# A change to a kernel

A Trainium2 kernel in raw Bass. Each change is traced through the code before it is run; then its result is given, and at the end why.

## The inputs

From the reference program:

~~~python
kernel_name = 'mk_audio_tower_d2_tok_aud1d512_r4_7bc3e2'
~~~

The reference program's inputs, by name, type and shape:

~~~text
x: float32 [64, 5000]
L0_tok_weight: float32 [16, 5000, 128]
L0_tok_bias: float32 [16, 128]
L0_tok_mask: float32 [5000, 128]
L0_attn_Wq: float32 [128, 512]
L0_attn_Wkv: float32 [128, 1024]
L0_attn_Wo: float32 [512, 128]
L0_attn_mu: float32 [2, 8, 64]
L0_attn_gamma: float32 [128]
L0_attn_beta: float32 [128]
L0_ffn_gate_w: float32 [64, 128]
L0_ffn_w1: float32 [64, 128, 128]
L0_ffn_w3: float32 [64, 128, 128]
L0_ffn_w2: float32 [64, 128, 128]
L0_ffn_sw1: float32 [128, 352]
L0_ffn_sw3: float32 [128, 352]
L0_ffn_sw2: float32 [352, 128]
L1_attn_ln1_g: float32 [128]
L1_attn_ln1_b: float32 [128]
L1_attn_Wq: float32 [128, 128]
L1_attn_bq: float32 [128]
L1_attn_Wk: float32 [128, 128]
L1_attn_bk: float32 [128]
L1_attn_Wv: float32 [128, 128]
L1_attn_bv: float32 [128]
L1_attn_Wo: float32 [128, 128]
L1_attn_bo: float32 [128]
L1_attn_ln2_g: float32 [128]
L1_attn_ln2_b: float32 [128]
L1_attn_W1: float32 [128, 512]
L1_attn_b1: float32 [512]
L1_attn_W2: float32 [512, 128]
L1_attn_b2: float32 [128]
L1_ffn_gate_w: float32 [8, 128]
L1_ffn_w1: float32 [8, 512, 128]
L1_ffn_w2: float32 [8, 128, 512]
L1_ffn_w3: float32 [8, 512, 128]
L1_ffn_sw1: float32 [512, 128]
L1_ffn_sw2: float32 [128, 512]
~~~

## The kernel

This version passes the check below. Parts that the changes do not touch are left out, as marked.

~~~python
from contextlib import ExitStack
import concourse.bass as bass
from concourse import mybir
F32 = mybir.dt.float32
F32R = mybir.dt.float32r
U32 = mybir.dt.uint32
ALU = mybir.AluOpType
ACT = mybir.ActivationFunctionType
AX = mybir.AxisListType
P = 128
S, B, D = 64, 16, 128
NT = S * B // P
ROWS = S * B
G = 5000
GT = G // P
GR = G - GT * P
NHEAD, DH = 8, 64
NC = NHEAD * DH // P
SCALE = DH ** -0.5
E0, K0 = 64, 8
SLOTS = 4
IS_CHUNKS = 3
H1, DH1 = 8, 16
FF = 512
E1, I1 = 8, 512
C1 = I1 // P
EPS = 1e-5
DEN_MIN = 1e-6
TOKW = B * D + S + D
RING = 6
FEW = P * 3
def audio_tower(nc, a, out):
    ctx = ExitStack()
    with ctx:
        def sb(name, shape, dt=F32):
            return ctx.enter_context(nc.sbuf_tensor(name, shape, dt))
        def sem(name):
            return ctx.enter_context(nc.semaphore(name))
        bank = [ctx.enter_context(nc.psum_tensor(f"bank{i}", [P, 512], F32)) for i in range(8)]
        comb_rows0 = nc.dram_tensor("comb_rows0", [E0, ROWS], F32).ap()
        comb_rows1 = nc.dram_tensor("comb_rows1", [E1 * C1, ROWS], F32).ap()
        ident = sb("ident", [P, P])
        headones = sb("headones", [P, P])
# ... lines 44 to 47 left out
        wq = sb("wq", [P, NHEAD * DH])
        wkv = sb("wkv", [P, 2 * NHEAD * DH])
        wo = sb("wo", [P, NC, D])
        mu = sb("mu", [P, 2, NC])
# ... lines 52 to 66 left out
        H = sb("H", [P, NT, D])
        Y = sb("Y", [P, NT, D])
        XN = sb("XN", [P, NT, D])
        stats = sb("stats", [P, NT, 6])
        mv = sb("mv", [P, NT, 2])
        var_eps = sb("var_eps", [P, NT])
        neg_half = sb("neg_half", [P, NT])
        rstd = sb("rstd", [P, NT])
        over = ring[:].rearrange("p j n -> p (j n)")
        FT = over[:, 0:4 * ROWS].rearrange("p (f r) -> p f r", r=ROWS)
        eq = over[:, 4 * ROWS:6 * ROWS].rearrange("p (j r) -> p j r", r=ROWS)
        rq = over[:, 6 * ROWS:8 * ROWS].rearrange("p (j r) -> p j r", r=ROWS)
        QT = over[:, 8 * ROWS:9 * ROWS]
        KT = over[:, 9 * ROWS:10 * ROWS]
        HT = over[:, 10 * ROWS:11 * ROWS]
        HN = over[:, 11 * ROWS:12 * ROWS].rearrange("p (t d) -> p t d", d=D)
        X1 = over[:, 12 * ROWS:13 * ROWS].rearrange("p (t d) -> p t d", d=D)
        xs = [sb(f"xs{u}", [P, D]) for u in range(2)]
        hT = [sb(f"hT{u}", [P, P]) for u in range(2)]
        qc = [sb(f"qc{u}", [P, 2, NC, P]) for u in range(2)]
        qsq = [sb(f"qsq{u}", [P, 2, NC, P]) for u in range(2)]
        km2 = [sb(f"km2{u}", [P, NC, P]) for u in range(2)]
        ksq = [sb(f"ksq{u}", [P, NC, P]) for u in range(2)]
        vt = [sb(f"vt{u}", [P, NHEAD * DH]) for u in range(2)]
        z1 = [sb(f"z1{u}", [P, NHEAD, S]) for u in range(2)]
        sc = [sb(f"sc{u}", [P, NHEAD, S]) for u in range(2)]
        pT = [sb(f"pT{u}", [P, NC, P]) for u in range(2)]
        vecT = [sb(f"vecT{u}", [P, NC, 2, S]) for u in range(2)]
        rmin = [sb(f"rmin{u}", [P, NHEAD]) for u in range(2)]
        rsum = [sb(f"rsum{u}", [P, NHEAD]) for u in range(2)]
        XT = sb("XT", [P, ROWS])
# ... lines 98 to 118 left out
        VA = sb("VA", [P, NT, H1, DH1 + 1])
        qbd = [qc[u][:].rearrange("p a c r -> p (a c) r") for u in range(2)]
        am = [qsq[u][:].rearrange("p a c r -> p (a c) r") for u in range(2)]
        den = sb("den", [P, NT, H1])
        rden = sb("rden", [P, NT, H1])
        AO = XN
        onescol = sb("onescol", [P, S])
        bias0, bias1 = (qc[u][0:1, :, :, :].rearrange("p a c r -> p (a c r)") for u in range(2))
# ... lines 127 to 143 left out
        N_FIRST = 3
        N_CONSTS = 16 * (len(consts) - N_FIRST)
        names = """first_loaded const_loaded tail_loaded tok_masked tok_used tok_done h0_ready fill_done
# ... lines 147 to 159 left out
        WS = W1 + E1 * C1
        WEND = WS + C1
        def wait(eng, name, value):
            if not isinstance(value, int) or value > 0:
                eng.wait_ge(s[name], value)
        def pairs(eng, body, n):
            body(0)
            with eng.Fori(1, n) as i:
                body(i)
        def chunks(eng, body, layer):
            first, end = ((0, W1), (W1, WEND))[layer]
            loop0 = -(-(first + IS_CHUNKS + 1) // SLOTS)
            loop1 = (W1 if layer == 0 else WS) // SLOTS
            for w in range(first, SLOTS * loop0):
                body(w, w // SLOTS, w % SLOTS, min(w - first, 2))
            with eng.Fori(loop0, loop1) as i:
                for u in range(SLOTS):
                    body(SLOTS * i + u, i, u, 2)
            for w in range(SLOTS * loop1, end):
                body(w, w // SLOTS, w % SLOTS, 2)
        def is_last(w):
            return isinstance(w, int) and w + 1 in (W1, WEND)
        def is_gelu(w):
            return isinstance(w, int) and w >= WS
# ... lines 184 to 231 left out
        def _(act):
            for n, (dst, src) in enumerate(consts):
                act.dma_start(dst, src).then_inc(s["first_loaded" if n < N_FIRST else "const_loaded"], 16)
            act.wait_ge(s["tok_done"], 1)
            for h in range(2):
                nc.scalar.copy(H[:, 4 * h:4 * h + 4, :], bank[h][:].rearrange("p (t d) -> p t d", d=D)
                               ).then_inc(s["h0_ready"], 1)
            def in_front(i, u):
                t = 2 * i + u
                act.wait_ge(s["xT_done"], t + 1)
                wait(act, "v_done", t - 1)
                nc.scalar.copy(hT[u][:], bank[0][:, 0:P]).then_inc(s["hT_ready"], 1)
                act.wait_ge(s["k_done"], t + 1)
                wait(act, "x_done", 2 * (t - 1))
                kp = bank[2][:].rearrange("p (c r) -> p c r", c=NC)
                nc.scalar.mul(km2[u][:], kp, -2.0).then_inc(s["k_read"], 1)
                nc.scalar.activation(ksq[u][:], kp, ACT.Square).then_inc(s["k_read"], 1)
                act.wait_ge(s["v_done"], t + 1)
                wait(act, "pv_done", t - 1)
                nc.scalar.copy(vt[u][:], bank[3][:]).then_inc(s["v_read"], 1)
            def distance1(i, u):
                t = 2 * i + u
                act.wait_ge(s["x_done"], 2 * t + 2)
                wait(act, "m_done", t - 1)
                nc.scalar.mul(z1[u][:], bank[5][:].rearrange("p (n j) -> p n j", j=S), 1.5 * SCALE
                              ).then_inc(s["z1_read"], 1)
            def prob(i, u):
                t = 2 * i + u
                act.wait_ge(s["e_ready"], t + 1)
                nc.scalar.activation(sc[u][:], sc[u][:], ACT.Exp, scale=-1.0).then_inc(s["p_exp"], 1)
            def mix(i, u):
                t = 2 * i + u
                act.wait_ge(s["pT_done"], t + 1)
                wait(act, "pv_done", t - 1)
                nc.scalar.copy(pT[u][:], bank[6][:].rearrange("p (c r) -> p c r", c=NC)).then_inc(s["pT_ready"], 1)
                act.wait_ge(s["pv_done"], t + 1)
                wait(act, "wo_done", t - 1)
                nc.scalar.copy(vecT[u][:, :, 0, :], bank[6][:, 0:NC * S].rearrange("p (c i) -> p c i", c=NC)
                               ).then_inc(s["vec0_ready"], 1)
            def attention(i):
                in_front(i, 0)
                distance1(i, 0)
                in_front(i, 1)
                prob(i, 0)
                distance1(i, 1)
                prob(i, 1)
                mix(i, 0)
                mix(i, 1)
            pairs(act, attention, NT // 2)
# ... lines 281 to 294 left out
            def w13_high(w, i, u):
                act.wait_ge(s[f"few_loaded{u}"], 16 * (i + 1))
                wait(act, "h_done", 2 * (w - 1))
                wait(act, "w13l_ready", w - 1)
                nc.scalar.copy(fewh13[u % 2][:], few[u][:, 0:2 * P]).then_inc(s["w13h_ready"], 1)
# ... lines 300 to 303 left out
            def activate(n, m, gelu):
                act.wait_ge(s["h_done" if gelu else "h1_done"], n + 1)
                wait(act, "gated_ready", n - 1)
                nc.scalar.activation(act_s[m % 2][:], bank[m % 2][:], ACT.Gelu if gelu else ACT.Silu
                                     ).then_inc(s["act_ready"], 1)
            def hidden_high(n, m):
                act.wait_ge(s["hid_ready"], n + 1)
                wait(act, "y_done", n - 3)
                nc.scalar.copy(hidh[m % 4][:], hid[m % 2][:]).then_inc(s["hidh_ready"], 1)
            def chunk(w, i, u, age):
                n = 2 * w
                activate(n, 2 * u, is_gelu(w))
                if age:
                    hidden_high(n - 1, 2 * u - 1)
                if not is_last(w):
                    w13_high(w + 1, i + (u + 1) // SLOTS, (u + 1) % SLOTS)
                activate(n + 1, 2 * u + 1, is_gelu(w))
                hidden_high(n, 2 * u)
                w2_high(w, u)
                if is_last(w):
                    hidden_high(n + 1, 2 * u + 1)
            copy_transposed(0, XT_half)
            x_high(0, 0)
            act.wait_ge(s["logits_done"], 1)
            nc.scalar.copy(lg[:], bank[2][:].rearrange("p (t e) -> p t e", e=E0)).then_inc(s["logits_copied"], 1)
            for h in range(2):
                act.wait_ge(s["ht_done"], h + 1)
# ... lines 331 to 366 left out
        def _(pool):
            pool.memset(neg_half[:], -0.5).then_inc(s["fill_done"], 1)
            def root(k):
                pool.wait_ge(s["var_ready"], k)
                pool.wait_ge(s["fill_done"], 1)
                pool.tensor_tensor(rstd[:], var_eps[:], neg_half[:], ALU.pow).then_inc(s["rstd_ready"], 1)
            def q_squares(i, u):
                t = 2 * i + u
                pool.wait_ge(s["q_read"], t + 1)
                wait(pool, "x_done", 2 * (t - 1))
                pool.tensor_tensor(qsq[u][:], qc[u][:], qc[u][:], ALU.mult).then_inc(s["qsq_ready"], 1)
            def attention(i):
                q_squares(i, 0)
                q_squares(i, 1)
            def chunk(w, i, u, age):
                pool.wait_ge(s[f"row_loaded{u}"], 16 * (i + 1))
                for h in range(2):
                    n = 2 * w + h
                    pool.wait_ge(s["act_ready"], n + 1)
                    wait(pool, "hid_ready", n - 1)
                    pool.tensor_tensor(act_g[h][:], act_s[h][:], comb_b[u][:, 512 * h:512 * h + 512], ALU.mult
                                       ).then_inc(s["gated_ready"], 1)
            root(1)
            pairs(pool, attention, NT // 2)
# ... lines 391 to 395 left out
            for T in range(NT):
                pool.wait_ge(s["qk_ready"], 4)
                wait(pool, "at_done", 2 * (T - 1))
                pool.tensor_tensor(qbd[T % 2], QT[:, P * T:P * T + P].unsqueeze(1).broadcast_to([P, H1, P]),
                                   headmask[:].unsqueeze(2).broadcast_to([P, H1, P]), ALU.mult
# ... lines 401 to 405 left out
        def _(dve):
# ... lines 407 to 413 left out
                def link(self, ins):
                    self(ins)
                    self.sync()
            chain = Chain()
            def stats_of(src, k):
                for T in range(NT):
                    chain(dve.bn_stats(stats[:, T, :], src[:, T, :]))
                chain.sync()
                for T in range(NT):
                    chain(dve.bn_aggr(mv[:, T, :], stats[:, T, :]))
                chain.sync()
                dve.tensor_scalar(var_eps[:], mv[:, :, 1], EPS, None, ALU.add).then_inc(s["var_ready"], 1)
                dve.wait_ge(s["rstd_ready"], k)
            def normalised(dst, src, signal=None):
                for T in range(NT):
                    ins = dve.tensor_scalar(dst[:, T, :], src[:, T, :], mv[:, T, 0:1], rstd[:, T:T + 1],
                                            ALU.subtract, ALU.mult)
                    if signal and T == NT - 1:
                        ins.then_inc(s[signal], 1)
                    else:
                        chain(ins)
                if not signal:
                    chain.sync()
            def vec(n):
                return rowvec[:, n, :].unsqueeze(1).broadcast_to([P, NT, D])
            def mask(rows, slot_ap):
                w = slot_ap[:, 0:B * D].rearrange("p (b d) -> p b d", d=D)
                m = slot_ap[:, B * D + S:].unsqueeze(1).broadcast_to([rows, B, D])
                dve.tensor_tensor(w, w, m, ALU.mult).then_inc(s["tok_masked"], 1)
            dve.memset(onescol[:], 1.0).then_inc(s["dve_step"], 1)
            dve.memset(VA[:].rearrange("p t h d -> p (t h d)"), 1.0).then_inc(s["dve_step"], 1)
            chain.n = 2
            with dve.Fori(0, GT // RING) as r:
# ... lines 447 to 449 left out
            for j in range(GT % RING):
                dve.wait_ge(tok_loaded[j], 16 * (GT // RING + 1))
                mask(P, ring[:, j, :])
            dve.wait_ge(s["tail_loaded"], 16)
            mask(GR, tail)
            dve.wait_ge(s["h0_ready"], 2)
            stats_of(H, 1)
            dve.wait_ge(s["const_loaded"], N_CONSTS)
            def normed(i, u):
                t = 2 * i + u
                wait(dve, "y_ready", t - 1)
                wait(dve, "xT_done", t - 1)
                dve.tensor_scalar(xs[u][:], H[:, bass.ds(t, 1), :].rearrange("p a d -> p (a d)"),
                                  mv[:, bass.ds(t, 1), 0:1].rearrange("p a d -> p (a d)"), rstd[:, bass.ds(t, 1)],
                                  ALU.subtract, ALU.mult).then_inc(s["xs_ready"], 1)
            def queries(i, u):
                t = 2 * i + u
                dve.wait_ge(s["q_done"], t + 1)
                wait(dve, "x_done", 2 * (t - 1))
                wait(dve, "qsq_ready", t - 1)
                for c in range(2):
                    ins = dve.tensor_tensor(qc[u][:, c, :, :], bank[1][:].rearrange("p (c r) -> p c r", c=NC),
                                            mu[:, c, :].unsqueeze(2).broadcast_to([P, NC, P]), ALU.add)
                ins.then_inc(s["q_read"], 1)
            def nearer(i, u):
                t = 2 * i + u
                dve.wait_ge(s["z1_read"], t + 1)
                wait(dve, "pT_done", t - 1)
                dve.scalar_tensor_tensor(out=sc[u][:], in0=bank[4][:].rearrange("p (n j) -> p n j", j=S),
                                         scalar=0.5 * SCALE, in1=z1[u][:], op0=ALU.mult, op1=ALU.min
                                         ).then_inc(s["m_done"], 1)
            def shifted(i, u):
                t = 2 * i + u
                dve.wait_ge(s["m_done"], t + 1)
                chain.link(dve.tensor_reduce(rmin[u][:], sc[u][:], AX.X, ALU.min))
                chain.link(dve.tensor_scalar(rmin[u][:], rmin[u][:], 0.0, None, ALU.max))
                dve.scalar_tensor_tensor(out=sc[u][:], in0=sc[u][:], scalar=0.0,
                                         in1=rmin[u][:].unsqueeze(2).broadcast_to([P, 2 * NC, S]),
                                         op0=ALU.max, op1=ALU.subtract).then_inc(s["e_ready"], 1)
            def probs(i, u):
                t = 2 * i + u
                dve.wait_ge(s["p_exp"], t + 1)
                chain.link(dve.tensor_reduce(rsum[u][:], sc[u][:], AX.X, ALU.add))
                chain.link(dve.reciprocal(rsum[u][:], rsum[u][:]))
                dve.tensor_tensor(sc[u][:], sc[u][:], rsum[u][:].unsqueeze(2).broadcast_to([P, 2 * NC, S]),
                                  ALU.mult).then_inc(s["p_ready"], 1)
            def mixed(i, u):
                t = 2 * i + u
                dve.wait_ge(s["pv_done"], t + 1)
                wait(dve, "wo_done", t - 1)
                dve.tensor_copy(vecT[u][:, :, 1, :], bank[7][:, 0:NC * S].rearrange("p (c i) -> p c i", c=NC)
                                ).then_inc(s["vec1_ready"], 1)
                dve.wait_ge(s["wo_done"], t + 1)
                dve.tensor_tensor(Y[:, bass.ds(t, 1), :].rearrange("p a d -> p (a d)"), bank[0][:, P:2 * P],
                                  xs[u][:], ALU.add).then_inc(s["y_ready"], 1)
            STEPS = 8
            before = chain.n
            def attention(i):
                chain.base, chain.n = before + STEPS * i, 0
                normed(i, 0)
                queries(i, 0)
                normed(i, 1)
                nearer(i, 0)
                queries(i, 1)
                shifted(i, 0)
                nearer(i, 1)
                probs(i, 0)
                shifted(i, 1)
                probs(i, 1)
                mixed(i, 0)
                mixed(i, 1)
                assert chain.n == STEPS
            pairs(dve, attention, NT // 2)
            chain.base, chain.n = 0, before + STEPS * NT // 2
            dve.wait_ge(s["y_ready"], NT)
            stats_of(Y, 2)
            normalised(XN, Y)
# ... lines 527 to 541 left out
            TAKEN = -3.0e38
# ... lines 543 to 552 left out
            def w13_low(w, u):
                dve.wait_ge(s["w13h_ready"], w + 1)
                dve.tensor_tensor(fewl13[u % 2][:], few[u][:, 0:2 * P], fewh13[u % 2][:].bitcast(F32), ALU.subtract
                                  ).then_inc(s["w13l_ready"], 1)
# ... lines 557 to 560 left out
            def hidden(n, m, gelu):
                dve.wait_ge(s["gated_ready"], n + 1)
                dve.wait_ge(s["h_done"], n + 1)
                wait(dve, "hidh_ready", n - 1)
                wait(dve, "hidl_ready", n - 1)
                if gelu:
                    dve.tensor_copy(hid[m % 2][:], act_g[m % 2][:]).then_inc(s["hid_ready"], 1)
                else:
                    dve.tensor_tensor(hid[m % 2][:], bank[2 + m % 2][:], act_g[m % 2][:], ALU.mult
                                      ).then_inc(s["hid_ready"], 1)
            def hidden_low(n, m):
                dve.wait_ge(s["hidh_ready"], n + 1)
                dve.tensor_tensor(hidl[m % 4][:], hid[m % 2][:], hidh[m % 4][:].bitcast(F32), ALU.subtract
                                  ).then_inc(s["hidl_ready"], 1)
            def chunk(w, i, u, age):
                n = 2 * w
                hidden(n, 2 * u, is_gelu(w))
                if age:
                    hidden_low(n - 1, 2 * u - 1)
                if not is_last(w):
                    w13_low(w + 1, (u + 1) % SLOTS)
                hidden(n + 1, 2 * u + 1, is_gelu(w))
                hidden_low(n, 2 * u)
                w2_low(w, u)
                if is_last(w):
                    hidden_low(n + 1, 2 * u + 1)
# ... lines 587 to 671 left out
        def _(pe):
# ... lines 673 to 675 left out
            def tile_products(src, signal, stop=False):
                for h in range(2):
                    for b2 in range(2):
                        mm = tok_product(src, h, b2, start=False, stop=stop)
                mm.then_inc(s[signal], 1)
# ... lines 681 to 685 left out
            with pe.Fori(0, GT // RING) as r:
                for j in range(RING):
                    pe.wait_ge(s["tok_masked"], RING * r + j + 1)
                    tile_products(ring[:, j, :], "tok_used")
            for j in range(GT % RING):
                pe.wait_ge(s["tok_masked"], GT // RING * RING + j + 1)
                tile_products(ring[:, j, :], "tok_used")
            pe.wait_ge(s["tok_masked"], GT + 1)
            tile_products(tail, "tok_done", stop=True)
            def project(i, u):
                t = 2 * i + u
                pe.wait_ge(s["xs_ready"], t + 1)
                wait(pe, "hT_ready", t)
                pe.transpose(bank[0][:, 0:P], xs[u][:], ident[:]).then_inc(s["xT_done"], 1)
                pe.wait_ge(s["hT_ready"], t + 1)
                wait(pe, "q_read", t)
                for c in range(NC):
                    mm = pe.matmul(bank[1][:, P * c:P * c + P], wq[:, P * c:P * c + P], hT[u][:], start=True, stop=True)
                mm.then_inc(s["q_done"], 1)
                wait(pe, "k_read", 2 * t)
                for c in range(NC):
                    mm = pe.matmul(bank[2][:, P * c:P * c + P], wkv[:, P * c:P * c + P], hT[u][:], start=True, stop=True)
                mm.then_inc(s["k_done"], 1)
                wait(pe, "v_read", t)
                pe.matmul(bank[3][:], hT[u][:], wkv[:, NHEAD * DH:], start=True, stop=True).then_inc(s["v_done"], 1)
            def wait_apart():
                pe.wait_ge(s["const_loaded"], N_CONSTS)
            def distances(i, u):
                t = 2 * i + u
                pe.wait_ge(s["k_read"], 2 * t + 2)
                wait(pe, "m_done", t)
                wait(pe, "z1_read", t)
                for m in range(2):
                    pe.matmul(bank[4 + m][:], headones[:], ksq[u][:].rearrange("p c r -> p (c r)"),
                              start=True, stop=True)
                wait_apart()
                pe.wait_ge(s["q_read"], t + 1)
                def blocks(m, left, right):
                    for c in range(NC):
                        for b2 in range(2):
                            for n2 in range(2):
                                rows = slice(S * n2, S * n2 + S)
                                mm = pe.matmul(bank[4 + m][rows, S * (2 * c + b2):S * (2 * c + b2) + S],
                                               left(rows, c, b2), right(rows, c, b2), start=False,
                                               stop=True,
                                               skip_group_check=True)
                    return mm
                for m in range(2):
                    blocks(m, lambda r, c, b2: qc[u][r, m, c, S * b2:S * b2 + S],
                           lambda r, c, b2: km2[u][r, c, S * b2:S * b2 + S])
                wait_apart()
                pe.wait_ge(s["qsq_ready"], t + 1)
                for m in range(2):
                    blocks(m, lambda r, c, b2: qsq[u][r, m, c, S * b2:S * b2 + S],
                           lambda r, c, b2: onescol[r, :]).then_inc(s["x_done"], 1)
            def mix(i, u):
                t = 2 * i + u
                pe.wait_ge(s["p_ready"], t + 1)
                wait(pe, "vec0_ready", t)
                for c in range(NC):
                    mm = pe.transpose(bank[6][:, P * c:P * c + P], sc[u][:, 2 * c:2 * c + 2, :].rearrange(
                        "p n j -> p (n j)"), ident[:])
                mm.then_inc(s["pT_done"], 1)
                wait_apart()
                pe.wait_ge(s["pT_ready"], t + 1)
                pe.wait_ge(s["v_read"], t + 1)
                wait(pe, "vec1_ready", t)
                for c in range(NC):
                    for n2 in range(2):
                        for b2 in range(2):
                            rows = slice(S * b2, S * b2 + S)
                            mm = pe.matmul(bank[6 + b2][S * n2:S * n2 + S, S * c:S * c + S],
                                           vt[u][rows, DH * (2 * c + n2):DH * (2 * c + n2) + DH],
                                           pT[u][rows, c, S * n2:S * n2 + S], start=True, stop=True)
                mm.then_inc(s["pv_done"], 1)
                pe.wait_ge(s["vec0_ready"], t + 1)
                pe.wait_ge(s["vec1_ready"], t + 1)
                wait(pe, "y_ready", t)
                for c in range(NC):
                    mm = pe.matmul(bank[0][:, P:2 * P], vecT[u][:, c, :, :].rearrange("p b i -> p (b i)"), wo[:, c, :],
                                   start=(c == 0), stop=(c == NC - 1))
                mm.then_inc(s["wo_done"], 1)
            def attention(i):
                project(i, 0)
                distances(i, 0)
                project(i, 1)
                distances(i, 1)
                mix(i, 0)
                mix(i, 1)
            pe.wait_ge(s["dve_step"], 2)
            pe.wait_ge(s["const_loaded"], N_CONSTS)
            pairs(pe, attention, NT // 2)
            def transposed(src_tile, first_bank, signal):
# ... lines 779 to 907 left out
def kernel(**inputs):
# ... lines 909 to 921 left out
    arrays["iota8"] = np.tile(np.arange(E1, dtype=np.float32), (P, 1))
# ... lines 923 to 936 left out
    IS = x["L0_ffn_sw1"].shape[1]
# ... lines 938 to 957 left out
    a = {n: nc.dram_tensor(f"in_{n}", v.shape, F32, kind="ExternalInput").ap() for n, v in arrays.items()}
    out = nc.dram_tensor("out_0", (S, B, D), F32, kind="ExternalOutput").ap()
# ... lines 960 to 963 left out
~~~

## The check

Each version is built for the chip and then run in the instruction-level simulator with its race detector on. The run must end, and the outputs must be finite and agree with the reference within bounds. A version can fail by a data race, a semaphore race, a deadlock, NaN or inf, wrong values, a read of memory that it has not written, or a refusal by the build. The simulator fills memory that was never written with NaN and refuses most reads of bytes that still belong to an earlier tile.

## Change 1, to the kernel above

~~~diff
--- before.py
+++ after.py
@@ -83,9 +83,8 @@
         X1 = over[:, 12 * ROWS:13 * ROWS].rearrange("p (t d) -> p t d", d=D)
         xs = [sb(f"xs{u}", [P, D]) for u in range(2)]
         hT = [sb(f"hT{u}", [P, P]) for u in range(2)]
-        qc = [sb(f"qc{u}", [P, 2, NC, P]) for u in range(2)]
-        qsq = [sb(f"qsq{u}", [P, 2, NC, P]) for u in range(2)]
-        km2 = [sb(f"km2{u}", [P, NC, P]) for u in range(2)]
+        LQ = [[sb(f"LQ{u}{n2}", [P, 2, NC, P]) for n2 in range(2)] for u in range(2)]
+        RK = [[sb(f"RK{u}{n2}", [P, NC, P]) for n2 in range(2)] for u in range(2)]
         ksq = [sb(f"ksq{u}", [P, NC, P]) for u in range(2)]
         vt = [sb(f"vt{u}", [P, NHEAD * DH]) for u in range(2)]
         z1 = [sb(f"z1{u}", [P, NHEAD, S]) for u in range(2)]
@@ -117,13 +116,12 @@
         rs8 = sb("rs8", [P, NT])
         HN2 = HN
         VA = sb("VA", [P, NT, H1, DH1 + 1])
-        qbd = [qc[u][:].rearrange("p a c r -> p (a c) r") for u in range(2)]
-        am = [qsq[u][:].rearrange("p a c r -> p (a c) r") for u in range(2)]
+        qbd = [LQ[u][0][:].rearrange("p a c r -> p (a c) r") for u in range(2)]
+        am = [LQ[u][1][:].rearrange("p a c r -> p (a c) r") for u in range(2)]
         den = sb("den", [P, NT, H1])
         rden = sb("rden", [P, NT, H1])
         AO = XN
-        onescol = sb("onescol", [P, S])
-        bias0, bias1 = (qc[u][0:1, :, :, :].rearrange("p a c r -> p (a c r)") for u in range(2))
+        bias0, bias1 = (LQ[u][0][0:1, :, :, :].rearrange("p a c r -> p (a c r)") for u in range(2))
         consts = [
             (onesrow[:], a["onesrow"]),
             (bias0, a["tok_bias_row"][:, 0:B * D // 2]), (bias1, a["tok_bias_row"][:, B * D // 2:]),
@@ -143,7 +141,7 @@
             ["L0_attn_gamma", "L0_attn_beta", "L1_attn_ln1_g", "L1_attn_ln1_b", "L1_attn_ln2_g", "L1_attn_ln2_b"])]
         N_FIRST = 3
         N_CONSTS = 16 * (len(consts) - N_FIRST)
-        names = """first_loaded const_loaded tail_loaded tok_masked tok_used tok_done h0_ready fill_done
+        names = """first_loaded const_loaded tail_loaded tok_masked tok_used tok_done h0_ready fill_done ones_filled xn_ready
             var_ready rstd_ready dve_step
             xs_ready xT_done hT_ready q_done q_read k_done k_read v_done v_read qsq_ready x_done
             z1_read m_done e_ready p_exp p_ready pT_done pT_ready pv_done vec0_ready vec1_ready wo_done y_ready
@@ -162,10 +160,16 @@
         def wait(eng, name, value):
             if not isinstance(value, int) or value > 0:
                 eng.wait_ge(s[name], value)
-        def pairs(eng, body, n):
-            body(0)
-            with eng.Fori(1, n) as i:
-                body(i)
+        def steps(eng, step):
+            def peeled(t):
+                step(t, t % 2, lambda d: 0 <= t + d < NT)
+            for t in range(-2, 2):
+                peeled(t)
+            with eng.Fori(1, NT // 2 - 1) as i:
+                for u in range(2):
+                    step(2 * i + u, u, lambda d: True)
+            for t in range(NT - 2, NT + 1):
+                peeled(t)
         def chunks(eng, body, layer):
             first, end = ((0, W1), (W1, WEND))[layer]
             loop0 = -(-(first + IS_CHUNKS + 1) // SLOTS)
@@ -236,48 +240,49 @@
             for h in range(2):
                 nc.scalar.copy(H[:, 4 * h:4 * h + 4, :], bank[h][:].rearrange("p (t d) -> p t d", d=D)
                                ).then_inc(s["h0_ready"], 1)
-            def in_front(i, u):
-                t = 2 * i + u
-                act.wait_ge(s["xT_done"], t + 1)
-                wait(act, "v_done", t - 1)
-                nc.scalar.copy(hT[u][:], bank[0][:, 0:P]).then_inc(s["hT_ready"], 1)
-                act.wait_ge(s["k_done"], t + 1)
-                wait(act, "x_done", 2 * (t - 1))
-                kp = bank[2][:].rearrange("p (c r) -> p c r", c=NC)
-                nc.scalar.mul(km2[u][:], kp, -2.0).then_inc(s["k_read"], 1)
-                nc.scalar.activation(ksq[u][:], kp, ACT.Square).then_inc(s["k_read"], 1)
-                act.wait_ge(s["v_done"], t + 1)
-                wait(act, "pv_done", t - 1)
-                nc.scalar.copy(vt[u][:], bank[3][:]).then_inc(s["v_read"], 1)
-            def distance1(i, u):
-                t = 2 * i + u
-                act.wait_ge(s["x_done"], 2 * t + 2)
-                wait(act, "m_done", t - 1)
-                nc.scalar.mul(z1[u][:], bank[5][:].rearrange("p (n j) -> p n j", j=S), 1.5 * SCALE
-                              ).then_inc(s["z1_read"], 1)
-            def prob(i, u):
-                t = 2 * i + u
-                act.wait_ge(s["e_ready"], t + 1)
-                nc.scalar.activation(sc[u][:], sc[u][:], ACT.Exp, scale=-1.0).then_inc(s["p_exp"], 1)
-            def mix(i, u):
-                t = 2 * i + u
-                act.wait_ge(s["pT_done"], t + 1)
-                wait(act, "pv_done", t - 1)
-                nc.scalar.copy(pT[u][:], bank[6][:].rearrange("p (c r) -> p c r", c=NC)).then_inc(s["pT_ready"], 1)
-                act.wait_ge(s["pv_done"], t + 1)
-                wait(act, "wo_done", t - 1)
-                nc.scalar.copy(vecT[u][:, :, 0, :], bank[6][:, 0:NC * S].rearrange("p (c i) -> p c i", c=NC)
-                               ).then_inc(s["vec0_ready"], 1)
-            def attention(i):
-                in_front(i, 0)
-                distance1(i, 0)
-                in_front(i, 1)
-                prob(i, 0)
-                distance1(i, 1)
-                prob(i, 1)
-                mix(i, 0)
-                mix(i, 1)
-            pairs(act, attention, NT // 2)
+            def attention(t, u, has):
+                v = 1 - u
+                if has(1):
+                    act.wait_ge(s["k_done"], t + 2)
+                    wait(act, "x_done", 2 * t)
+                    for n2 in range(2):
+                        rows = slice(S * n2, S * n2 + S)
+                        nc.scalar.mul(RK[v][n2][rows, :, :], bank[2][rows, :].rearrange("p (c r) -> p c r", c=NC), -2.0
+                                      ).then_inc(s["k_read"], 1)
+                    nc.scalar.activation(ksq[v][:], bank[2][:].rearrange("p (c r) -> p c r", c=NC), ACT.Square
+                                         ).then_inc(s["k_read"], 1)
+                if has(-1):
+                    act.wait_ge(s["pT_done"], t)
+                    wait(act, "pv_done", t - 2)
+                    nc.scalar.copy(pT[v][:], bank[6][:].rearrange("p (c r) -> p c r", c=NC)).then_inc(s["pT_ready"], 1)
+                if has(1):
+                    act.wait_ge(s["q_read"], 4 * t + 8)
+                    for n2 in range(2):
+                        rows, other = slice(S * n2, S * n2 + S), slice(S * (1 - n2), S * (1 - n2) + S)
+                        nc.scalar.activation(LQ[v][n2][other, :, :, :], LQ[v][n2][rows, :, :, :], ACT.Square
+                                             ).then_inc(s["qsq_ready"], 1)
+                if has(0):
+                    act.wait_ge(s["x_done"], 2 * t + 2)
+                    wait(act, "m_done", t - 1)
+                    nc.scalar.mul(z1[u][:], bank[5][:].rearrange("p (n j) -> p n j", j=S), 1.5 * SCALE
+                                  ).then_inc(s["z1_read"], 1)
+                if has(-1):
+                    act.wait_ge(s["pv_done"], t)
+                    wait(act, "wo_done", t - 2)
+                    nc.scalar.copy(vecT[v][:, :, 0, :], bank[6][:, 0:NC * S].rearrange("p (c i) -> p c i", c=NC)
+                                   ).then_inc(s["vec0_ready"], 1)
+                if has(1):
+                    act.wait_ge(s["v_done"], t + 2)
+                    wait(act, "pv_done", t)
+                    nc.scalar.copy(vt[v][:], bank[3][:]).then_inc(s["v_read"], 1)
+                if has(2):
+                    act.wait_ge(s["xT_done"], t + 3)
+                    wait(act, "v_done", t + 1)
+                    nc.scalar.copy(hT[u][:], bank[0][:, 0:P]).then_inc(s["hT_ready"], 1)
+                if has(0):
+                    act.wait_ge(s["e_ready"], t + 1)
+                    nc.scalar.activation(sc[u][:], sc[u][:], ACT.Exp, scale=-1.0).then_inc(s["p_exp"], 1)
+            steps(act, attention)
             def copy_transposed(n, dst):
                 for h in range(2):
                     act.wait_ge(s["tr_done"], 2 * n + h + 1)
@@ -312,11 +317,11 @@
                 nc.scalar.copy(hidh[m % 4][:], hid[m % 2][:]).then_inc(s["hidh_ready"], 1)
             def chunk(w, i, u, age):
                 n = 2 * w
+                if not is_last(w):
+                    w13_high(w + 1, i + (u + 1) // SLOTS, (u + 1) % SLOTS)
                 activate(n, 2 * u, is_gelu(w))
                 if age:
                     hidden_high(n - 1, 2 * u - 1)
-                if not is_last(w):
-                    w13_high(w + 1, i + (u + 1) // SLOTS, (u + 1) % SLOTS)
                 activate(n + 1, 2 * u + 1, is_gelu(w))
                 hidden_high(n, 2 * u)
                 w2_high(w, u)
@@ -370,14 +375,11 @@
                 pool.wait_ge(s["var_ready"], k)
                 pool.wait_ge(s["fill_done"], 1)
                 pool.tensor_tensor(rstd[:], var_eps[:], neg_half[:], ALU.pow).then_inc(s["rstd_ready"], 1)
-            def q_squares(i, u):
-                t = 2 * i + u
-                pool.wait_ge(s["q_read"], t + 1)
-                wait(pool, "x_done", 2 * (t - 1))
-                pool.tensor_tensor(qsq[u][:], qc[u][:], qc[u][:], ALU.mult).then_inc(s["qsq_ready"], 1)
-            def attention(i):
-                q_squares(i, 0)
-                q_squares(i, 1)
+            def attention(t, u, has):
+                if has(2):
+                    wait(pool, "xT_done", t + 1)
+                    pool.tensor_copy(xs[u][:], XN[:, bass.ds(t + 2, 1), :].rearrange("p a d -> p (a d)")
+                                     ).then_inc(s["xs_ready"], 1)
             def chunk(w, i, u, age):
                 pool.wait_ge(s[f"row_loaded{u}"], 16 * (i + 1))
                 for h in range(2):
@@ -387,7 +389,8 @@
                     pool.tensor_tensor(act_g[h][:], act_s[h][:], comb_b[u][:, 512 * h:512 * h + 512], ALU.mult
                                        ).then_inc(s["gated_ready"], 1)
             root(1)
-            pairs(pool, attention, NT // 2)
+            pool.wait_ge(s["xn_ready"], 1)
+            steps(pool, attention)
             root(2)
             root(3)
             chunks(pool, chunk, 0)
@@ -440,9 +443,12 @@
                 w = slot_ap[:, 0:B * D].rearrange("p (b d) -> p b d", d=D)
                 m = slot_ap[:, B * D + S:].unsqueeze(1).broadcast_to([rows, B, D])
                 dve.tensor_tensor(w, w, m, ALU.mult).then_inc(s["tok_masked"], 1)
-            dve.memset(onescol[:], 1.0).then_inc(s["dve_step"], 1)
             dve.memset(VA[:].rearrange("p t h d -> p (t h d)"), 1.0).then_inc(s["dve_step"], 1)
-            chain.n = 2
+            chain.n = 1
+            for u in range(2):
+                for n2 in range(2):
+                    other = slice(S * (1 - n2), S * (1 - n2) + S)
+                    dve.memset(RK[u][n2][other, :, :], 1.0).then_inc(s["ones_filled"], 1)
             with dve.Fori(0, GT // RING) as r:
                 for j in range(RING):
                     dve.wait_ge(tok_loaded[j], 16 * (r + 1))
@@ -454,73 +460,54 @@
             mask(GR, tail)
             dve.wait_ge(s["h0_ready"], 2)
             stats_of(H, 1)
+            normalised(XN, H, "xn_ready")
             dve.wait_ge(s["const_loaded"], N_CONSTS)
-            def normed(i, u):
-                t = 2 * i + u
-                wait(dve, "y_ready", t - 1)
-                wait(dve, "xT_done", t - 1)
-                dve.tensor_scalar(xs[u][:], H[:, bass.ds(t, 1), :].rearrange("p a d -> p (a d)"),
-                                  mv[:, bass.ds(t, 1), 0:1].rearrange("p a d -> p (a d)"), rstd[:, bass.ds(t, 1)],
-                                  ALU.subtract, ALU.mult).then_inc(s["xs_ready"], 1)
-            def queries(i, u):
-                t = 2 * i + u
-                dve.wait_ge(s["q_done"], t + 1)
-                wait(dve, "x_done", 2 * (t - 1))
-                wait(dve, "qsq_ready", t - 1)
-                for c in range(2):
-                    ins = dve.tensor_tensor(qc[u][:, c, :, :], bank[1][:].rearrange("p (c r) -> p c r", c=NC),
-                                            mu[:, c, :].unsqueeze(2).broadcast_to([P, NC, P]), ALU.add)
-                ins.then_inc(s["q_read"], 1)
-            def nearer(i, u):
-                t = 2 * i + u
-                dve.wait_ge(s["z1_read"], t + 1)
-                wait(dve, "pT_done", t - 1)
-                dve.scalar_tensor_tensor(out=sc[u][:], in0=bank[4][:].rearrange("p (n j) -> p n j", j=S),
-                                         scalar=0.5 * SCALE, in1=z1[u][:], op0=ALU.mult, op1=ALU.min
-                                         ).then_inc(s["m_done"], 1)
-            def shifted(i, u):
-                t = 2 * i + u
-                dve.wait_ge(s["m_done"], t + 1)
-                chain.link(dve.tensor_reduce(rmin[u][:], sc[u][:], AX.X, ALU.min))
-                chain.link(dve.tensor_scalar(rmin[u][:], rmin[u][:], 0.0, None, ALU.max))
-                dve.scalar_tensor_tensor(out=sc[u][:], in0=sc[u][:], scalar=0.0,
-                                         in1=rmin[u][:].unsqueeze(2).broadcast_to([P, 2 * NC, S]),
-                                         op0=ALU.max, op1=ALU.subtract).then_inc(s["e_ready"], 1)
-            def probs(i, u):
-                t = 2 * i + u
-                dve.wait_ge(s["p_exp"], t + 1)
-                chain.link(dve.tensor_reduce(rsum[u][:], sc[u][:], AX.X, ALU.add))
-                chain.link(dve.reciprocal(rsum[u][:], rsum[u][:]))
-                dve.tensor_tensor(sc[u][:], sc[u][:], rsum[u][:].unsqueeze(2).broadcast_to([P, 2 * NC, S]),
-                                  ALU.mult).then_inc(s["p_ready"], 1)
-            def mixed(i, u):
-                t = 2 * i + u
-                dve.wait_ge(s["pv_done"], t + 1)
-                wait(dve, "wo_done", t - 1)
-                dve.tensor_copy(vecT[u][:, :, 1, :], bank[7][:, 0:NC * S].rearrange("p (c i) -> p c i", c=NC)
-                                ).then_inc(s["vec1_ready"], 1)
-                dve.wait_ge(s["wo_done"], t + 1)
-                dve.tensor_tensor(Y[:, bass.ds(t, 1), :].rearrange("p a d -> p (a d)"), bank[0][:, P:2 * P],
-                                  xs[u][:], ALU.add).then_inc(s["y_ready"], 1)
-            STEPS = 8
+            dve.wait_ge(s["xn_ready"], 1)
             before = chain.n
-            def attention(i):
-                chain.base, chain.n = before + STEPS * i, 0
-                normed(i, 0)
-                queries(i, 0)
-                normed(i, 1)
-                nearer(i, 0)
-                queries(i, 1)
-                shifted(i, 0)
-                nearer(i, 1)
-                probs(i, 0)
-                shifted(i, 1)
-                probs(i, 1)
-                mixed(i, 0)
-                mixed(i, 1)
-                assert chain.n == STEPS
-            pairs(dve, attention, NT // 2)
-            chain.base, chain.n = 0, before + STEPS * NT // 2
+            def attention(t, u, has):
+                v = 1 - u
+                chain.base, chain.n = before + 4 * t, 0
+                if has(1):
+                    dve.wait_ge(s["q_done"], t + 2)
+                    wait(dve, "x_done", 2 * t)
+                    for n2 in range(2):
+                        rows = slice(S * n2, S * n2 + S)
+                        for c in range(2):
+                            dve.tensor_tensor(LQ[v][n2][rows, c, :, :],
+                                              bank[1][rows, :].rearrange("p (c r) -> p c r", c=NC),
+                                              mu[rows, c, :].unsqueeze(2).broadcast_to([S, NC, P]), ALU.add
+                                              ).then_inc(s["q_read"], 1)
+                if has(-1):
+                    dve.wait_ge(s["pv_done"], t)
+                    wait(dve, "wo_done", t - 2)
+                    dve.tensor_copy(vecT[v][:, :, 1, :], bank[7][:, 0:NC * S].rearrange("p (c i) -> p c i", c=NC)
+                                    ).then_inc(s["vec1_ready"], 1)
+                if has(0):
+                    dve.wait_ge(s["z1_read"], t + 1)
+                    wait(dve, "pT_done", t - 1)
+                    dve.scalar_tensor_tensor(out=sc[u][:], in0=bank[4][:].rearrange("p (n j) -> p n j", j=S),
+                                             scalar=0.5 * SCALE, in1=z1[u][:], op0=ALU.mult, op1=ALU.min
+                                             ).then_inc(s["m_done"], 1)
+                    dve.wait_ge(s["m_done"], t + 1)
+                    chain.link(dve.tensor_reduce(rmin[u][:], sc[u][:], AX.X, ALU.min))
+                    chain.link(dve.tensor_scalar(rmin[u][:], rmin[u][:], 0.0, None, ALU.max))
+                    dve.scalar_tensor_tensor(out=sc[u][:], in0=sc[u][:], scalar=0.0,
+                                             in1=rmin[u][:].unsqueeze(2).broadcast_to([P, 2 * NC, S]),
+                                             op0=ALU.max, op1=ALU.subtract).then_inc(s["e_ready"], 1)
+                if has(-1):
+                    dve.wait_ge(s["wo_done"], t)
+                    dve.tensor_tensor(Y[:, bass.ds(t - 1, 1), :].rearrange("p a d -> p (a d)"), bank[7][:, 2 * P:3 * P],
+                                      XN[:, bass.ds(t - 1, 1), :].rearrange("p a d -> p (a d)"), ALU.add
+                                      ).then_inc(s["y_ready"], 1)
+                if has(0):
+                    dve.wait_ge(s["p_exp"], t + 1)
+                    chain.link(dve.tensor_reduce(rsum[u][:], sc[u][:], AX.X, ALU.add))
+                    chain.link(dve.reciprocal(rsum[u][:], rsum[u][:]))
+                    dve.tensor_tensor(sc[u][:], sc[u][:], rsum[u][:].unsqueeze(2).broadcast_to([P, 2 * NC, S]),
+                                      ALU.mult).then_inc(s["p_ready"], 1)
+                    assert chain.n == 4
+            steps(dve, attention)
+            chain.base, chain.n = 0, before + 4 * NT
             dve.wait_ge(s["y_ready"], NT)
             stats_of(Y, 2)
             normalised(XN, Y)
@@ -574,11 +561,11 @@
                                   ).then_inc(s["hidl_ready"], 1)
             def chunk(w, i, u, age):
                 n = 2 * w
+                if not is_last(w):
+                    w13_low(w + 1, (u + 1) % SLOTS)
                 hidden(n, 2 * u, is_gelu(w))
                 if age:
                     hidden_low(n - 1, 2 * u - 1)
-                if not is_last(w):
-                    w13_low(w + 1, (u + 1) % SLOTS)
                 hidden(n + 1, 2 * u + 1, is_gelu(w))
                 hidden_low(n, 2 * u)
                 w2_low(w, u)
@@ -692,89 +679,80 @@
                 tile_products(ring[:, j, :], "tok_used")
             pe.wait_ge(s["tok_masked"], GT + 1)
             tile_products(tail, "tok_done", stop=True)
-            def project(i, u):
-                t = 2 * i + u
-                pe.wait_ge(s["xs_ready"], t + 1)
-                wait(pe, "hT_ready", t)
-                pe.transpose(bank[0][:, 0:P], xs[u][:], ident[:]).then_inc(s["xT_done"], 1)
-                pe.wait_ge(s["hT_ready"], t + 1)
-                wait(pe, "q_read", t)
-                for c in range(NC):
-                    mm = pe.matmul(bank[1][:, P * c:P * c + P], wq[:, P * c:P * c + P], hT[u][:], start=True, stop=True)
-                mm.then_inc(s["q_done"], 1)
-                wait(pe, "k_read", 2 * t)
-                for c in range(NC):
-                    mm = pe.matmul(bank[2][:, P * c:P * c + P], wkv[:, P * c:P * c + P], hT[u][:], start=True, stop=True)
-                mm.then_inc(s["k_done"], 1)
-                wait(pe, "v_read", t)
-                pe.matmul(bank[3][:], hT[u][:], wkv[:, NHEAD * DH:], start=True, stop=True).then_inc(s["v_done"], 1)
             def wait_apart():
                 pe.wait_ge(s["const_loaded"], N_CONSTS)
-            def distances(i, u):
-                t = 2 * i + u
-                pe.wait_ge(s["k_read"], 2 * t + 2)
-                wait(pe, "m_done", t)
-                wait(pe, "z1_read", t)
-                for m in range(2):
-                    pe.matmul(bank[4 + m][:], headones[:], ksq[u][:].rearrange("p c r -> p (c r)"),
-                              start=True, stop=True)
-                wait_apart()
-                pe.wait_ge(s["q_read"], t + 1)
-                def blocks(m, left, right):
+            def distances(u, m):
+                for c in range(NC):
+                    for b2 in range(2):
+                        for n2 in range(2):
+                            mm = pe.matmul(bank[4 + m][S * n2:S * n2 + S, S * (2 * c + b2):S * (2 * c + b2) + S],
+                                           LQ[u][n2][:, m, c, S * b2:S * b2 + S], RK[u][n2][:, c, S * b2:S * b2 + S],
+                                           start=False, stop=True, skip_group_check=True)
+                mm.then_inc(s["x_done"], 1)
+            def attention(t, u, has):
+                v = 1 - u
+                if has(0):
+                    pe.wait_ge(s["k_read"], 3 * t + 3)
+                    wait(pe, "m_done", t)
+                    wait(pe, "z1_read", t)
+                    for m in range(2):
+                        pe.matmul(bank[4 + m][:], headones[:], ksq[u][:].rearrange("p c r -> p (c r)"),
+                                  start=True, stop=True)
+                if has(1):
+                    pe.wait_ge(s["hT_ready"], t + 2)
+                    wait(pe, "q_read", 4 * t + 4)
                     for c in range(NC):
-                        for b2 in range(2):
-                            for n2 in range(2):
-                                rows = slice(S * n2, S * n2 + S)
-                                mm = pe.matmul(bank[4 + m][rows, S * (2 * c + b2):S * (2 * c + b2) + S],
-                                               left(rows, c, b2), right(rows, c, b2), start=False,
-                                               stop=True,
-                                               skip_group_check=True)
-                    return mm
-                for m in range(2):
-                    blocks(m, lambda r, c, b2: qc[u][r, m, c, S * b2:S * b2 + S],
-                           lambda r, c, b2: km2[u][r, c, S * b2:S * b2 + S])
-                wait_apart()
-                pe.wait_ge(s["qsq_ready"], t + 1)
-                for m in range(2):
-                    blocks(m, lambda r, c, b2: qsq[u][r, m, c, S * b2:S * b2 + S],
-                           lambda r, c, b2: onescol[r, :]).then_inc(s["x_done"], 1)
-            def mix(i, u):
-                t = 2 * i + u
-                pe.wait_ge(s["p_ready"], t + 1)
-                wait(pe, "vec0_ready", t)
-                for c in range(NC):
-                    mm = pe.transpose(bank[6][:, P * c:P * c + P], sc[u][:, 2 * c:2 * c + 2, :].rearrange(
-                        "p n j -> p (n j)"), ident[:])
-                mm.then_inc(s["pT_done"], 1)
-                wait_apart()
-                pe.wait_ge(s["pT_ready"], t + 1)
-                pe.wait_ge(s["v_read"], t + 1)
-                wait(pe, "vec1_ready", t)
-                for c in range(NC):
-                    for n2 in range(2):
-                        for b2 in range(2):
-                            rows = slice(S * b2, S * b2 + S)
-                            mm = pe.matmul(bank[6 + b2][S * n2:S * n2 + S, S * c:S * c + S],
-                                           vt[u][rows, DH * (2 * c + n2):DH * (2 * c + n2) + DH],
-                                           pT[u][rows, c, S * n2:S * n2 + S], start=True, stop=True)
-                mm.then_inc(s["pv_done"], 1)
-                pe.wait_ge(s["vec0_ready"], t + 1)
-                pe.wait_ge(s["vec1_ready"], t + 1)
-                wait(pe, "y_ready", t)
-                for c in range(NC):
-                    mm = pe.matmul(bank[0][:, P:2 * P], vecT[u][:, c, :, :].rearrange("p b i -> p (b i)"), wo[:, c, :],
-                                   start=(c == 0), stop=(c == NC - 1))
-                mm.then_inc(s["wo_done"], 1)
-            def attention(i):
-                project(i, 0)
-                distances(i, 0)
-                project(i, 1)
-                distances(i, 1)
-                mix(i, 0)
-                mix(i, 1)
-            pe.wait_ge(s["dve_step"], 2)
+                        mm = pe.matmul(bank[1][:, P * c:P * c + P], wq[:, P * c:P * c + P], hT[v][:],
+                                       start=True, stop=True)
+                    mm.then_inc(s["q_done"], 1)
+                    wait(pe, "k_read", 3 * t + 3)
+                    for c in range(NC):
+                        mm = pe.matmul(bank[2][:, P * c:P * c + P], wkv[:, P * c:P * c + P], hT[v][:],
+                                       start=True, stop=True)
+                    mm.then_inc(s["k_done"], 1)
+                if has(0):
+                    pe.wait_ge(s["qsq_ready"], 2 * t + 2)
+                    distances(u, 0)
+                if has(-1):
+                    pe.wait_ge(s["p_ready"], t)
+                    wait(pe, "vec0_ready", t - 1)
+                    for c in range(NC):
+                        mm = pe.transpose(bank[6][:, P * c:P * c + P], sc[v][:, 2 * c:2 * c + 2, :].rearrange(
+                            "p n j -> p (n j)"), ident[:])
+                    mm.then_inc(s["pT_done"], 1)
+                if has(0):
+                    distances(u, 1)
+                if has(-1):
+                    wait_apart()
+                    pe.wait_ge(s["pT_ready"], t)
+                    pe.wait_ge(s["v_read"], t)
+                    wait(pe, "y_ready", t - 1)
+                    for c in range(NC):
+                        for n2 in range(2):
+                            for b2 in range(2):
+                                rows = slice(S * b2, S * b2 + S)
+                                mm = pe.matmul(bank[6 + b2][S * n2:S * n2 + S, S * c:S * c + S],
+                                               vt[v][rows, DH * (2 * c + n2):DH * (2 * c + n2) + DH],
+                                               pT[v][rows, c, S * n2:S * n2 + S], start=True, stop=True)
+                    mm.then_inc(s["pv_done"], 1)
+                if has(1):
+                    wait(pe, "v_read", t + 1)
+                    pe.matmul(bank[3][:], hT[v][:], wkv[:, NHEAD * DH:], start=True, stop=True
+                              ).then_inc(s["v_done"], 1)
+                if has(2):
+                    pe.wait_ge(s["xs_ready"], t + 3)
+                    wait(pe, "hT_ready", t + 2)
+                    pe.transpose(bank[0][:, 0:P], xs[u][:], ident[:]).then_inc(s["xT_done"], 1)
+                if has(-1):
+                    pe.wait_ge(s["vec0_ready"], t)
+                    pe.wait_ge(s["vec1_ready"], t)
+                    for c in range(NC):
+                        mm = pe.matmul(bank[7][:, 2 * P:3 * P], vecT[v][:, c, :, :].rearrange("p b i -> p (b i)"),
+                                       wo[:, c, :], start=(c == 0), stop=(c == NC - 1))
+                    mm.then_inc(s["wo_done"], 1)
             pe.wait_ge(s["const_loaded"], N_CONSTS)
-            pairs(pe, attention, NT // 2)
+            pe.wait_ge(s["ones_filled"], 4)
+            steps(pe, attention)
             def transposed(src_tile, first_bank, signal):
                 for T in range(NT):
                     tr = pe.transpose(bank[first_bank + T // 4][:, P * (T % 4):P * (T % 4) + P], src_tile(T), ident[:])
~~~

### Trace

1. The diff, hunk by hunk.
 - Buffers: `qc`, `qsq`, `km2` and `onescol` go. `LQ[u][n2]` [128,2,4,128] and `RK[u][n2]` [128,4,128] come in. `qbd`, `am`, `bias0` and `bias1` become views of `LQ`.
 - Semaphores `ones_filled` and `xn_ready` are added. `pairs` becomes `steps`, a skewed loop over t = -2..8.
 - ACT: attention is rewritten over banks 2, 6, 5, 3, 0, with `k_read` 3 per tile and `qsq_ready` 2. `w13_high` moves to the front of `chunk`.
 - Pool: squaring goes; it copies `XN` to `xs`.
 - DVE: `RK` ones memsets, `normalised(XN, H, "xn_ready")`, `q_read` 4 per tile, Y from `bank[7][:, 2 * P:3 * P]`. `w13_low` moves.
 - PE: K=128 distances, wo into bank 7, `dve_step` wait dropped.

2. Space. LQ is 4 x 4096 B, equal to qc plus qsq. RK is 4 x 2048 = 8192 B against 4096 for km2, and onescol frees 256 B. Growth is 3840 B per partition; the total cannot be formed because declarations are left out.

3. Loop shape. NT = 8. Peeled t = -2, -1, 0, 1; `Fori(1, 3)` gives t = 2..5; peeled t = 6, 7, 8. In the middle `has` is always true: t+2 is at most 7 and t-1 at least 1. `-1 % 2` is 1 in Python, so parities hold. Every tile 0..7 is visited once per stage.

4. Does the new product equal the old? Rows n2 of `LQ[u][n2]` hold q+mu and the other 64 rows its square. `RK[u][n2]` holds -2k in rows n2 and ones opposite. One K=128 product therefore gives -2qk + q², added to the headones product, which opened banks 4 and 5 with `start=True` over all 128 partitions and 512 columns. The bits are set on every column, so `start=False` adds. The formula matches the removed two-pass form.

5. Who writes those bytes before the first read? Ones: four DVE memsets, closed by `pe.wait_ge(s["ones_filled"], 4)`. ACT's -2k touches only rows n2, so the ones survive. Queries: 4 DVE writes per tile; ACT waits `q_read` 4t+8 for tile t+1, i.e. 4 at t=-1. PE waits `qsq_ready` 2t+2, which follows `q_read` through ACT. Keys: `k_read` 3t+3. The Square reads 64 partitions from one half and writes the other, starts 0 and 64; the Trainium skill states no prohibition on ACT output starting in another quadrant, so some legality risk remains. Operands are SBUF, fp32, and do not overlap.

6. Overwrite of double buffers. At step t, tile t+1 lands in index v, last used by tile t-1. Both DVE and ACT wait `x_done` 2t, exactly tile t-1's two increments, after PE's ordered reads of LQ, RK and ksq. `hT[u]` for t+2 waits `v_done` t+1; `vt[v]` waits `pv_done` t; `pT[v]` waits `pv_done` t-2; `vecT[v]` waits `wo_done` t-2; `sc[u]` waits `pT_done` t-1; `z1[u]` waits `m_done` t-1; `xs[u]` waits `xT_done` t+1. Each is the last reader's count.

7. PSUM banks. Bank 0: the transpose waits `hT_ready` t+2. Bank 1: `q_read` 4t+4. Bank 2: `k_read` 3t+3, covering both multiplies and the square. Bank 3: `v_read` t+1. Banks 4 and 5: `m_done` t, `z1_read` t; DVE reads bank 4 after `z1_read`, which followed `x_done` 2t+2. Bank 6: transposes wait `vec0_ready` t-1, pv waits `pT_ready` t. Bank 7 now has pv, the DVE copy, wo and the Y read: wo waits `vec1_ready` t and the next pv waits `y_ready` t-1 in its own step. Can pv's `start=True` clear wo's partial sum? No, the wo group is finished and Y read by then.

8. Row tiles. The Trainium skill's PSUM page says writes from different row tiles must not share a bank at once. Distances now use all rows, so dropping two `wait_apart()` calls there exposes nothing. The pv products keep row tile b2 on bank 6+b2.

9. Deadlock, first trips. t=-2: Pool fills xs[0], PE transposes (`xT_done` 1), ACT copies (`hT_ready` 1). t=-1: PE passes `hT_ready` 1, does q, k, v and the second transpose after `xs_ready` 2; ACT takes `k_done` 1, then `q_read` 4 from DVE, `v_done` 1, `xT_done` 2. At t=0 PE needs `k_read` 3 and `qsq_ready` 2: both given.

10. A middle trip, t=3. PE: `p_ready` 3 comes from DVE's t=2 end, needing `p_exp` 3 from ACT's t=2 end. PE then issues `distances(u,1)` and waits `pT_ready` 3; ACT reaches that copy after `k_done` 5, issued earlier by PE. `vec0_ready` 3 sits behind ACT's wait on `x_done` 8, already issued before pv. DVE's Y waits `wo_done` 3, which needs only `vec1_ready` 3, earlier on DVE. There is no cycle. The last step, t=8, has only has(-1) stages, with `p_ready` 8 and `y_ready` 7 given.

11. Chain counts. Before attention: 1 + 8 + 8 + 7 = 24 (the eighth normalise signals `xn_ready`). Each tile links 4; base is 24 + 4t; the end is 24 + 32, equal to `before + 4 * NT`. Does `xn_ready` cover the seven earlier tiles? The skill describes VectorE as strict FIFO, so the last one's completion stands for them. The body of `__call__` is left out.

12. The dropped `dve_step` 2 wait also covered VA. VA's memset is count 1, and the first `chain.sync()` in `stats_of` passes it; PE sees later DVE signals.

13. XN lifetime. `normalised(XN, Y)` runs after `y_ready` NT; each Y follows PE's use of that tile's xs, which follows Pool's read. The view `bias0` was read by token products before any `q_done`, so DVE's overwrite is ordered.

14. Moved `w13_high(w+1)`: it needs `h_done` 2w and `w13l_ready` w. ACT has passed `activate(2w-1)` and `hidden_high(2w-2)`; DVE gave count w in chunk w-2. The old user of fewh13 is chunk w-1, covered by both waits. `w13_low(w+1)` waits `w13h_ready` w+2, issued first in ACT's chunk. PE's chunk is left out; since ACT's `activate(2w-1)` precedes `hidden_high(2w-2)`, nothing PE can need before `h_done` 2w appears to lie behind the moved call.

15. No fault stands. The riskiest access is wo's reuse of bank 7 beside pv and Y, closed by `wait(pe, "y_ready", t - 1)`. Residual risk is the cross-half Square, the unseen space total and the unseen PE chunk. The forecast is a pass.

Verdict before the run: it passes the check (chance of passing: 83 in 100).

### Result

The version passed the check.

## Why change 1 passed

A near version failed with a data race:

~~~text
PsumBankConflict: PSUM bank conflict (core 0): PE WRITE(bank0) and the earlier Activation READ(bank0) both use PSUM bank 0, partitions 0-31, and nothing orders them: the earlier instruction is Activation instruction #61 and engine PE is only synchronized with Activation instructions through #59.
Prior Instruction I-458 : ACT TensorCopy wait:S[v_done]>=2 out=[dt.float32@hT1_set:[[128, 128], [1, 128]]] in=[dt.float32@bank0_set:[[512, 128], [1, 128]]]  update:S[hT_ready]++1
[cut]
~~~

From that version to this one:

~~~diff
--- before.py
+++ after.py
@@ -497,5 +497,5 @@
                 if has(-1):
                     dve.wait_ge(s["wo_done"], t)
-                    dve.tensor_tensor(Y[:, bass.ds(t - 1, 1), :].rearrange("p a d -> p (a d)"), bank[0][:, P:2 * P],
+                    dve.tensor_tensor(Y[:, bass.ds(t - 1, 1), :].rearrange("p a d -> p (a d)"), bank[7][:, 2 * P:3 * P],
                                       XN[:, bass.ds(t - 1, 1), :].rearrange("p a d -> p (a d)"), ALU.add
                                       ).then_inc(s["y_ready"], 1)
@@ -727,5 +727,5 @@
                     pe.wait_ge(s["pT_ready"], t)
                     pe.wait_ge(s["v_read"], t)
-                    wait(pe, "vec1_ready", t - 1)
+                    wait(pe, "y_ready", t - 1)
                     for c in range(NC):
                         for n2 in range(2):
@@ -747,7 +747,6 @@
                     pe.wait_ge(s["vec0_ready"], t)
                     pe.wait_ge(s["vec1_ready"], t)
-                    wait(pe, "y_ready", t - 1)
                     for c in range(NC):
-                        mm = pe.matmul(bank[0][:, P:2 * P], vecT[v][:, c, :, :].rearrange("p b i -> p (b i)"),
+                        mm = pe.matmul(bank[7][:, 2 * P:3 * P], vecT[v][:, c, :, :].rearrange("p b i -> p (b i)"),
                                        wo[:, c, :], start=(c == 0), stop=(c == NC - 1))
                     mm.then_inc(s["wo_done"], 1)
~~~

The weakest place is where the output projection `wo` accumulates. In step t, PE transposes tile t+2 into `bank[0][:, 0:P]`, ACT copies that to `hT[u]`, and PE goes on to the `wo` products without waiting for that copy. Just before them PE waits on `vec0_ready` t and `vec1_ready` t (in the near version also on `y_ready` t-1, a DVE count). ACT issues the `vecT` copy, then the `vt` copy, then the `hT` copy, so `vec0_ready` says nothing about the last.

The near version wrote `wo` to `bank[0][:, P:2 * P]`. Its message fits t = 1 (`S[v_done]>=2`, `hT1`): PE knows ACT through #59, and the `hT` read of bank 0 is #61, two later, as printed. Different columns do not help: the PSUM page of the Trainium skill makes the unit bank × quadrant.

This version uses `bank[7][:, 2 * P:3 * P]`, which ACT never touches in the attention. Bank 0 is then rewritten only by transposes behind `wait(pe, "hT_ready", t + 2)`. On bank 7 DVE's `vecT` read precedes `vec1_ready`, and its Y read is closed by `wait(pe, "y_ready", t - 1)`, now ahead of the pv products.

In the kernel before the change `wo` also used bank 0, but `mix` came after `project(i, 1)`, whose `pe.wait_ge(s["hT_ready"], t + 1)` had already covered both copies.

The trace in hindsight. Step 7 decided it: bank 0 is left to the transposes under `hT_ready` t+2, and bank 7's readers are closed by `vec1_ready` t and `y_ready` t-1. One slip: step 10 says that `wo_done` 3 needs only `vec1_ready` 3, but PE also waits there on `vec0_ready` 3, which the step had placed one sentence earlier; its conclusion stands. The near run shows that the placement of `wo` was fragile, but its message concerns bank 0 and ACT's read; it does not test bank 7 beside pv and Y, the access that step 15 named.

Step 11 takes strict FIFO as completion order for `xn_ready`; the skill calls the queue FIFO but also warns of unsynchronised same-engine reads, so that is an inference. Steps 11, 12, 13 and 14 rest partly on left-out lines (`__call__`, the token bias products, PE's `chunk`).

The pass settles, for build and simulator, the cross-half Square, the space total and the moved `w13_high`; nothing about the chip was run.

To carry over. When a software-pipelined reorder puts a matmul into a bank whose other columns another engine still reads, check that PE's latest wait covers that engine's last read of the bank, not merely an earlier instruction on the same engine.
